# A change to a kernel

A Trainium2 kernel in Tile. Each change is traced through the code before it is run; then its result is given, and at the end why.

## The inputs

The reference program's inputs, by name, type and shape:

~~~text
x: float32 [8, 256, 32, 32]
L0_conv_ln_w: float32 [4, 256]
L0_conv_ln_b: float32 [4, 256]
L0_conv_in_proj_w: float32 [4, 1024, 256]
L0_conv_conv_w: float32 [4, 512, 4]
L0_conv_conv_b: float32 [4, 512]
L0_conv_x_proj_w: float32 [4, 48, 512]
L0_conv_dt_proj_w: float32 [4, 512, 16]
L0_conv_dt_proj_b: float32 [4, 512]
L0_conv_A_log: float32 [4, 512, 16]
L0_conv_D: float32 [4, 512]
L0_conv_out_proj_w: float32 [4, 256, 512]
L0_conv_se_w1: float32 [64, 256]
L0_conv_se_b1: float32 [64]
L0_conv_se_w2: float32 [256, 64]
L0_conv_se_b2: float32 [256]
L0_conv_bn_w: float32 [256]
L0_conv_bn_b: float32 [256]
L1_conv_w_proj: float32 [256, 768]
L1_conv_b_proj: float32 [768]
L1_conv_w_out: float32 [256, 256]
L1_conv_b_out: float32 [256]
L2_conv_Wq: float32 [256, 256]
L2_conv_bq: float32 [256]
L2_conv_Wk: float32 [256, 256]
L2_conv_bk: float32 [256]
L2_conv_Wv: float32 [256, 256]
L2_conv_bv: float32 [256]
L2_conv_gamma: float32 [1]
L3_conv_Wq: float32 [256, 256]
L3_conv_bq: float32 [256]
L3_conv_Wk: float32 [256, 256]
L3_conv_bk: float32 [256]
L3_conv_Wv: float32 [256, 256]
L3_conv_bv: float32 [256]
L3_conv_Wo: float32 [256, 256]
L3_conv_bo: float32 [256]
~~~

## The kernel

This version passes the check below.

~~~python
import math
from contextlib import ExitStack
from itertools import chain
import numpy as np
import concourse.bass as bass
import concourse.tile as tile
from concourse import mybir
from concourse._compat import with_exitstack
from concourse.masks import make_identity
F32 = mybir.dt.float32
AF = mybir.ActivationFunctionType
ALU = mybir.AluOpType
AX = mybir.AxisListType
PSUM = bass.MemoryType.PSUM
DRAM = bass.MemoryType.DRAM
P = 128
B, C, HW = 8, 256, 1024
CT = C // P
T = 512
NCH = HW // T
NL, DI, DS, DTR, K = 4, 512, 16, 16, 4
DT = DI // P
NG = 2
TT = HW // P
H = P // 2
NB = T // P
NGR = DS // NG
X_B, X_C, XP = 32, 96, 112
V_CW, V_CB, V_DB, V_AL, V_D, V_LW, V_LB, V_N = 0, 16, 20, 24, 88, 92, 94, 96
G_SEB2, G_BNW, G_BNB, G_BQ1, G_BK1, G_BO1, G_BQ2, G_BK2, G_BQ3, G_BK3, G_BO3, G_N = range(0, 24, 2)
def mamba_phase(tc, ctx, a, spill, ident, gvec, stats):
    nc = tc.nc
    cst = ctx.enter_context(tc.tile_pool(name="m_cst", bufs=1))
    wp = ctx.enter_context(tc.tile_pool(name="m_w", bufs=1))
    wk1 = ctx.enter_context(tc.tile_pool(name="m_wk1", bufs=1))
    wk2 = ctx.enter_context(tc.tile_pool(name="m_wk2", bufs=2))
    wk5 = ctx.enter_context(tc.tile_pool(name="m_wk5", bufs=5))
    wk3 = ctx.enter_context(tc.tile_pool(name="m_wk3", bufs=3))
    dgp = ctx.enter_context(tc.tile_pool(name="m_dg", bufs=NGR + 3))
    dap = ctx.enter_context(tc.tile_pool(name="m_da", bufs=8))
    drp = ctx.enter_context(tc.tile_pool(name="m_dr", bufs=3, space=DRAM))
    ps_b = ctx.enter_context(tc.tile_pool(name="m_psb", bufs=2, space=PSUM))
    ps_y = ctx.enter_context(tc.tile_pool(name="m_psy", bufs=1, space=PSUM))
    ps_m = ctx.enter_context(tc.tile_pool(name="m_psm", bufs=2, space=PSUM))
    mean_w = cst.tile([P, P], F32, name="mean_w")
    nc.gpsimd.memset(mean_w, 1.0 / C)
    eps = cst.tile([P, 1], F32, name="eps")
    nc.gpsimd.memset(eps, 1e-5)
    twin = cst.tile([P, H], F32, name="twin")
    for r in range(2):
        nc.vector.tensor_copy(twin[r * H:(r + 1) * H, :], ident[r * H:(r + 1) * H, r * H:(r + 1) * H])
    se1 = cst.tile([P, CT, 64], F32, name="se1")
    nc.sync.dma_start(se1, a["se_w1"])
    se2 = cst.tile([64, C], F32, name="se2")
    nc.sync.dma_start(se2, a["se_w2"])
    seb1 = cst.tile([64, 1], F32, name="seb1")
    nc.sync.dma_start(seb1, a["se_b1"])
    def weights(l):
        w = {}
        v = w["vec"] = wp.tile([P, V_N], F32, name=f"vec{l}", tag="vec", bufs=2)
        nc.sync.dma_start(v, a["m_vec"][l])
        w["in"] = wp.tile([P, CT, 2 * DI], F32, name=f"win{l}", tag="win")
        nc.sync.dma_start(w["in"], a["m_in"][l])
        w["x"] = wp.tile([P, DT, XP], F32, name=f"wx{l}", tag="wx")
        nc.sync.dma_start(w["x"], a["m_x"][l])
        w["dt"] = wp.tile([H + DTR, DI], F32, name=f"wdt{l}", tag="wdt")
        for r in range(2):
            nc.sync.dma_start(w["dt"][r * H:r * H + DTR, :], a["m_dt"][l])
        w["A"] = wp.tile([P, DT * DS], F32, name=f"A{l}", tag="A", bufs=2)
        nc.scalar.activation(w["A"], v[:, V_AL:V_AL + DT * DS], AF.Exp)
        nc.vector.tensor_scalar_mul(w["A"], w["A"], -1.0)
        w["cd"] = wp.tile([P, DT * K, H], F32, name=f"cd{l}", tag="cd")
        for j in range(DT * K):
            nc.gpsimd.tensor_scalar_mul(w["cd"][:, j, :], twin, v[:, V_CW + j:V_CW + j + 1])
        w["dd"] = wp.tile([P, DT, H], F32, name=f"dd{l}", tag="dd", bufs=2)
        for j in range(DT):
            nc.gpsimd.tensor_scalar_mul(w["dd"][:, j, :], twin, v[:, V_D + j:V_D + j + 1])
        ps = ps_m.tile([P, T], F32, name=f"pib{l}", tag="mm")
        for e in range(2 * DT):
            for k in range(CT):
                nc.tensor.matmul(ps[:, e:e + 1], lhsT=w["in"][:, k, e * P:(e + 1) * P], rhs=v[:, V_LB + k:V_LB + k + 1],
                                 start=(k == 0), stop=(k == CT - 1))
        w["ib"] = wp.tile([P, 2 * DT], F32, name=f"ib{l}", tag="ib")
        nc.vector.tensor_copy(w["ib"], ps[:, :2 * DT])
        for k in range(CT):
            nc.vector.tensor_scalar_mul(w["in"][:, k, :], w["in"][:, k, :], v[:, V_LW + k:V_LW + k + 1])
        return w
    def out_weights(l, w):
        w["out"] = wp.tile([P, DT, C], F32, name=f"wo{l}", tag="wo")
        nc.sync.dma_start(w["out"], a["m_out"][l])
    def exp_ln_table():
        tc.keep_in_program_order(nc.scalar.preload_act_table_set("natural_log_exp_and_others"))
    def tokens(t):
        return t.rearrange("p (b h t) -> p h b t", h=2, b=NB)
    def halves(t):
        return t.rearrange("p (h b t) -> p h b t", h=2, b=NB)
    def inward(s):
        l, u, b, c, st = s["l"], s["name"], s["b"], s["c"], s["st"]
        w = s["w"] = layers[l]
        x = load_x(s, "x")
        pmu = ps_m.tile([P, T], F32, name=f"pmu{u}", tag="mm")
        for k in range(CT):
            nc.tensor.matmul(pmu, lhsT=mean_w, rhs=x[:, k, :], start=(k == 0), stop=(k == CT - 1))
        xn = wk1.tile([P, CT, T], F32, name=f"xn{u}", tag="xn")
        nc.vector.tensor_tensor(xn, x, pmu.unsqueeze(1).to_broadcast([P, CT, T]), ALU.subtract)
        sq = wk1.tile([P, CT, T], F32, name=f"sq{u}", tag="sq")
        nc.scalar.activation(sq, xn, AF.Square)
        yield
        pvar = ps_m.tile([P, T], F32, name=f"pvar{u}", tag="mm")
        for k in range(CT):
            nc.tensor.matmul(pvar, lhsT=mean_w, rhs=sq[:, k, :], start=(k == 0), stop=(k == CT - 1))
        rstd = sq[:, 0, :]
        nc.scalar.activation(rstd, pvar, AF.Ln, bias=eps)
        nc.scalar.activation(rstd, rstd, AF.Exp, scale=-0.5)
        nc.vector.tensor_tensor(xn, xn, rstd.unsqueeze(1).to_broadcast([P, CT, T]), ALU.mult)
        yield
        def in_proj(e):
            ps = ps_m.tile([P, T], F32, name=f"pin{u}_{e}", tag="mm")
            for k in range(CT):
                nc.tensor.matmul(ps, lhsT=w["in"][:, k, e * P:(e + 1) * P], rhs=xn[:, k, :],
                                 start=(k == 0), stop=(k == CT - 1))
            return ps
        if c == 0:
            st["tail"] = [wk2.tile([P, 2, K - 1], F32, name=f"tail{u}_{q}", tag=f"tail{q}") for q in range(DT // 2)]
        s["xin"] = []
        for q in range(DT // 2):
            xr = wk1.tile([P, 2, K - 1 + T], F32, name=f"xr{u}_{q}", tag="xr")
            if c == 0:
                nc.gpsimd.memset(xr[:, :, 0:K - 1], 0.0)
            else:
                nc.gpsimd.tensor_copy(xr[:, :, 0:K - 1], st["tail"][q])
            for e in range(2):
                j = 2 * q + e
                ps = in_proj(j)
                nc.scalar.activation(xr[:, e, K - 1:], ps, AF.Identity, bias=w["ib"][:, j:j + 1])
                yield
            pcs = [ps_m.tile([P, T], F32, name=f"pc{u}_{q}_{r}", tag="mm") for r in range(2)]
            for k in range(K):
                for r in range(2):
                    for e in range(2):
                        j = 2 * q + e
                        nc.tensor.matmul(pcs[r][e * H:(e + 1) * H, :], lhsT=w["cd"][r * H:(r + 1) * H, j * K + k, :],
                                         rhs=xr[r * H:(r + 1) * H, e, k:k + T], start=(k == 0), stop=(k == K - 1))
            xin = wk5.tile([P, 2, T], F32, name=f"xin{u}_{q}", tag="xin")
            for r in range(2):
                nc.scalar.activation(xin[:, r, :], pcs[r], AF.Identity, bias=w["vec"][:, V_CB + 2 * q + r:V_CB + 2 * q + r + 1])
            s["xin"].append(xin)
            if c == 0:
                nc.gpsimd.tensor_copy(st["tail"][q], xr[:, :, T:T + K - 1])
            yield
        sz = s["sz"] = wk3.tile([P, DT, T], F32, name=f"sz{u}", tag="sz")
        for e in range(DT):
            ps = in_proj(DT + e)
            nc.scalar.activation(sz[:, e, :], ps, AF.Identity, bias=w["ib"][:, DT + e:DT + e + 1])
            if e < DT - 1:
                yield
        for q in range(DT // 2):
            nc.scalar.activation(s["xin"][q], s["xin"][q], AF.Silu)
        nc.scalar.activation(sz, sz, AF.Silu)
        exp_ln_table()
        if s["last"] and l + 1 < NL:
            more_weights(l + 1)
        yield
    def onward(s):
        w, u, xin = s["w"], s["name"], s["xin"]
        def col(i):
            return w["vec"][:, i:i + 1]
        pp = ps_m.tile([P, T], F32, name=f"pp{u}", tag="mm")
        for i in range(DT):
            nc.tensor.matmul(pp[:XP, :], lhsT=w["x"][:, i, :], rhs=xin[i // 2][:, i % 2, :], start=(i == 0), stop=(i == DT - 1))
        proj = wk1.tile([XP, T], F32, name=f"proj{u}", tag="proj")
        nc.scalar.copy(tokens(proj), halves(pp[:XP, :]))
        cd = s["cd"] = drp.tile([DS, T], F32, name=f"cdr{u}", tag="cdr")
        for h in range(2):
            nc.sync.dma_start(halves(cd)[:, h], tokens(proj[X_C:X_C + DS, :])[:, h])
        yield
        pb = ps_m.tile([P, NB, DS], F32, name=f"pb{u}", tag="mm")
        for k in range(NB):
            nc.tensor.transpose(pb[:, k, :], proj[X_B:X_B + DS, k * P:(k + 1) * P], ident[X_B:X_B + DS, X_B:X_B + DS])
        bt = s["bt"] = wk2.tile([P, NB, DS], F32, name=f"bt{u}", tag="bt")
        nc.scalar.copy(bt, pb)
        s["dt"], s["dtxT"], s["dg"] = [], [], []
        for q in range(DT // 2):
            dt = wk3.tile([P, 2, T], F32, name=f"dt{u}_{q}", tag="dt")
            s["dt"].append(dt)
            e = wk1.tile([P, 2, T], F32, name=f"e{u}_{q}", tag="e")
            for r in range(2):
                i = 2 * q + r
                pd = ps_m.tile([P, T], F32, name=f"pd{u}_{i}", tag="mm")
                nc.tensor.matmul(pd, lhsT=w["dt"][r * H:r * H + DTR, i * P:(i + 1) * P], rhs=tokens(proj[r * H:r * H + DTR, :]),
                                 start=True, stop=True)
                nc.scalar.activation(e[:, r, :], pd, AF.Abs, bias=col(V_DB + i))
                nc.scalar.activation(dt[:, r, :], pd, AF.Relu, bias=col(V_DB + i))
            nc.scalar.activation(e, e, AF.Exp, scale=-1.0)
            yield
            one = wk1.tile([P, 2, T], F32, name=f"one{u}_{q}", tag="dtx")
            nc.scalar.activation(one, e, AF.Identity, bias=1.0)
            ln = wk1.tile([P, 2, T], F32, name=f"ln{u}_{q}", tag="sq")
            nc.scalar.activation(ln, one, AF.Ln)
            nc.vector.scalar_tensor_tensor(e, one, 1.0, e, ALU.subtract, ALU.subtract)
            nc.vector.tensor_tensor(dt, dt, e, ALU.subtract)
            nc.vector.tensor_tensor(dt, dt, ln, ALU.add)
            yield
        for q in range(DT // 2):
            dtx = wk1.tile([P, 2, T], F32, name=f"dtx{u}_{q}", tag="dtx")
            for i in range(2):
                nc.gpsimd.tensor_tensor(tokens(dtx[:, i, :]), halves(s["dt"][q][:, i, :]), halves(xin[q][:, i, :]), ALU.mult)
            dtxT = wk3.tile([P, 2, NB, P], F32, name=f"dtxT{u}_{q}", tag="dtxT")
            s["dtxT"].append(dtxT)
            yield
            for i in range(2):
                pt = ps_m.tile([P, NB, P], F32, name=f"pt{u}_{q}_{i}", tag="mm")
                for k in range(NB):
                    nc.tensor.transpose(pt[:, k, :], dtx[:, i, k * P:(k + 1) * P], ident)
                nc.scalar.copy(dtxT[:, i, :, :], pt)
            yield
    def diagonal(s):
        g, bt = len(s["dg"]), s["bt"]
        dg = dgp.tile([P, NB, H, NG], F32, name=f"dg{s['name']}_{g}", tag="dg")
        nc.gpsimd.tensor_tensor(dg, twin.unsqueeze(1).unsqueeze(3).to_broadcast([P, NB, H, NG]),
                                bt[:, :, NG * g:NG * (g + 1)].unsqueeze(2).to_broadcast([P, NB, H, NG]), ALU.mult)
        s["dg"].append(dg)
    def load_x(s, what):
        x = wk2.tile([P, CT, T], F32, name=f"{what}{s['name']}", tag="x")
        b, c = s["b"], s["c"]
        src = a["x"][b].rearrange("(k p) t -> p k t", p=P)[:, :, c * T:(c + 1) * T] if s["l"] == 0 else spill[b][c]
        nc.sync.dma_start(x, src)
        return x
    def outward(s):
        w, u, b, c, st = s["w"], s["name"], s["b"], s["c"], s["st"]
        x = load_x(s, "xo")
        for m in range(CT):
            po = ps_m.tile([P, T], F32, name=f"po{u}_{m}", tag="mm")
            for i in range(DT):
                nc.tensor.matmul(po, lhsT=w["out"][:, i, m * P:(m + 1) * P], rhs=s["sz"][:, i, :],
                                 start=(i == 0), stop=(i == DT - 1))
                if i == 1:
                    yield
            nc.vector.tensor_tensor(x[:, m, :], po, x[:, m, :], ALU.add)
            if m == 0:
                yield
        nc.sync.dma_start(spill[b][c], x)
        if s["l"] < NL - 1:
            return
        if c == 0:
            st["sm"] = wk2.tile([P, NCH, CT], F32, name=f"sm{b}", tag="sm")
        nc.vector.tensor_reduce(st["sm"][:, c, :], x, AX.X, ALU.add)
        yield
        if c < NCH - 1:
            return
        p1 = ps_m.tile([P, T], F32, name=f"se1_{b}", tag="mm")
        for k in range(CT * NCH):
            nc.tensor.matmul(p1[:64, 0:1], lhsT=se1[:, k % CT, :], rhs=st["sm"][:, k // CT, k % CT:k % CT + 1],
                             start=(k == 0), stop=(k == CT * NCH - 1))
        g1 = wk2.tile([64, 1], F32, name=f"g1_{b}", tag="g1")
        nc.scalar.activation(g1, p1[:64, 0:1], AF.Relu, scale=1.0 / HW, bias=seb1)
        yield
        p2 = ps_m.tile([P, T], F32, name=f"se2_{b}", tag="mm")
        for m in range(CT):
            nc.tensor.matmul(p2[:, m:m + 1], lhsT=se2[:, m * P:(m + 1) * P], rhs=g1, start=True, stop=True)
        g2 = wk2.tile([P, CT], F32, name=f"g2_{b}", tag="g2")
        nc.vector.tensor_tensor(g2, p2[:, :CT], gvec[:, G_SEB2:G_SEB2 + CT], ALU.add)
        nc.scalar.activation(g2, g2, AF.Sigmoid)
        exp_ln_table()
        yield
        for h in range(NCH):
            y = x if h == c else wk1.tile([P, CT, T], F32, name=f"sx{b}_{h}", tag="dtx")
            if h != c:
                nc.sync.dma_start(y, spill[b][h])
            r = wk1.tile([P, CT, T], F32, name=f"res{b}_{h}", tag="e")
            nc.sync.dma_start(r, a["x"][b].rearrange("(k p) t -> p k t", p=P)[:, :, h * T:(h + 1) * T])
            for m in range(CT):
                nc.vector.scalar_tensor_tensor(y[:, m, :], y[:, m, :], g2[:, m:m + 1], r[:, m, :], ALU.mult, ALU.add)
                nc.vector.bn_stats(stats[:, m, (b * NCH + h) * 6:(b * NCH + h + 1) * 6], y[:, m, :])
            nc.sync.dma_start(spill[b][h], y)
            yield
    def forced(s, q, g, i):
        bx = ps_b.tile([P, T, NG], F32, name=f"bx{s['name']}_{q}_{g}_{i}", tag="bx")
        for k in range(NB):
            for h in range(2):
                for r in range(2):
                    t = h * (T // 2) + k * H
                    nc.tensor.matmul(bx[r * H:(r + 1) * H, t:t + H, :], lhsT=s["dtxT"][q][h * H:(h + 1) * H, i, k, r * H:(r + 1) * H],
                                     rhs=s["dg"][g][h * H:(h + 1) * H, k, :, :], start=True, stop=True)
        return bx
    def decays(s, q, g):
        das = []
        for i in range(2):
            for j in range(NG):
                da = dap.tile([P, T], F32, name=f"da{s['name']}_{q}_{g}_{i}_{j}", tag="da")
                nn = (2 * q + i) * DS + NG * g + j
                nc.scalar.activation(da, s["dt"][q][:, i, :], AF.Exp, scale=s["w"]["A"][:, nn:nn + 1])
                das.append(da)
        return das
    def summed(s, q, g, j, h):
        if g == 0 and j == 0:
            s["y"] = [ps_y.tile([P, T], F32, name=f"y{s['name']}_{q}_{r}", tag=f"y{r}") for r in range(2)]
            for r in range(2):
                for i in range(2):
                    nc.tensor.matmul(s["y"][r][i * H:(i + 1) * H, :], lhsT=s["w"]["dd"][r * H:(r + 1) * H, 2 * q + i, :],
                                     rhs=s["xin"][q][r * H:(r + 1) * H, i, :], start=True, stop=False)
        for r in range(2):
            for i in range(2):
                nc.tensor.matmul(s["y"][r][i * H:(i + 1) * H, :], lhsT=twin[r * H:(r + 1) * H, :], rhs=h[r * H:(r + 1) * H, i, j, :],
                                 start=False, stop=(g == NGR - 1 and j == NG - 1))
    def gate(s, q):
        for r in range(2):
            z = s["sz"][:, 2 * q + r, :]
            nc.vector.tensor_tensor(z, s["y"][r], z, ALU.mult)
    units = []
    for l in range(NL):
        for b in range(B):
            st = {}
            for c in range(NCH):
                units.append({"l": l, "b": b, "c": c, "st": st, "name": f"{l}_{b}_{c}", "last": (b, c) == (B - 1, NCH - 1)})
    steps = [(s, q, g) for s in units for q in range(DT // 2) for g in range(NGR)]
    per_unit = len(steps) // len(units)
    das, cts, hs = {}, {}, {}
    def ahead(i):
        if i >= len(steps):
            return
        s, q, g = steps[i]
        ct = cts[i] = wk3.tile([P, NG, T], F32, name=f"ct{s['name']}_{q}_{g}", tag="ct")
        nc.sync.dma_start(ct, s["cd"][NG * g:NG * (g + 1), :].partition_broadcast(P))
        das[i] = decays(s, q, g)
    def state(i, k, bx):
        s, q, g = steps[i]
        if k == 0:
            hs[i] = wk3.tile([P, 2, NG, T], F32, name=f"h{s['name']}_{q}_{g}", tag="h")
        c, st = s["c"], s["st"]
        if c == 0 and "h" not in st:
            st["h"] = wk2.tile([P, DT // 2, NGR, 2, NG], F32, name=f"hc{s['name']}", tag="hc")
        for j in range(NG):
            init = 0.0 if c == 0 else st["h"][:, q, g, k, j:j + 1]
            nc.vector.tensor_tensor_scan(hs[i][:, k, j, :], das[i][2 * k + j], bx[:, :, j], init, ALU.mult, ALU.add)
    def product(i):
        s, q, g = steps[i]
        h = hs[i]
        if s["c"] < NCH - 1:
            nc.scalar.copy(s["st"]["h"][:, q, g, :, :], h[:, :, :, T - 1])
        nc.gpsimd.tensor_tensor(h, h, cts.pop(i).unsqueeze(1).to_broadcast([P, 2, NG, T]), ALU.mult)
        del das[i]
    layers = []
    def more_weights(l):
        layers.append(weights(l))
    def run(what):
        for _ in what:
            pass
    more_weights(0)
    run(inward(units[0]))
    run(onward(units[0]))
    for _ in range(NGR):
        diagonal(units[0])
    run(inward(units[1]))
    out_weights(0, layers[0])
    LAG, AHEAD = 2, 2
    for i in range(AHEAD):
        ahead(i)
    AT = ((inward, 2, (0, 1, 2, 3, 5, 6, 8, 9, 11, 12, 13, 14)), (onward, 1, (1, 3, 5, 7, 8, 9, 10, 11, 12)),
          (outward, -1, (3, 4, 6, 7, 9, 10, 11, 12, 13)))
    DIAGONALS = (4, 5, 6, 10, 11, 12, 13, 14)
    side = {}
    for i in range(len(steps) + LAG):
        n, at = divmod(i, per_unit)
        if i < len(steps):
            ahead(i + AHEAD)
            bxs = [forced(*steps[i], k) for k in range(2)]
            for k in range(2):
                state(i, k, bxs[k])
            product(i)
        if i >= LAG:
            s, q, g = steps[i - LAG]
            for j in range(NG):
                summed(s, q, g, j, hs[i - LAG])
            del hs[i - LAG]
            if g == NGR - 1:
                gate(s, q)
        if n == len(units):
            continue
        for what, d, when in AT:
            if not 0 <= n + d < len(units) or at not in when:
                continue
            if at == when[0]:
                side[what] = what(units[n + d])
            next(side[what], None)
            if at == when[-1]:
                run(side.pop(what))
                if what == outward and "out" not in units[n]["w"]:
                    out_weights(units[n]["l"], units[n]["w"])
        if at in DIAGONALS and n + 1 < len(units):
            diagonal(units[n + 1])
    run(outward(units[-1]))
ATT_W = ("wq1", "wk1", "wv1", "wo1", "wq2", "wk2", "wv2", "wq3", "wk3", "wv3", "wo3")
def bn_scale(nc, cst, gvec, stats):
    eps = cst.tile([P, 1], F32, name="eps2")
    nc.gpsimd.memset(eps, 1e-5)
    mv = cst.tile([P, CT, 2], F32, name="mv")
    bsc = cst.tile([P, CT], F32, name="bsc")
    for m in range(CT):
        nc.vector.bn_aggr(mv[:, m, :], stats[:, m, :])
    nc.scalar.activation(bsc, mv[:, :, 1], AF.Ln, bias=eps)
    nc.scalar.activation(bsc, bsc, AF.Exp, scale=-0.5)
    nc.vector.tensor_tensor(bsc, bsc, gvec[:, G_BNW:G_BNW + CT], ALU.mult)
    return mv, bsc
LAG = {1: 3, 2: 2}
BESIDE = {(0, 1): 13, (1, 3): 49, (1, 1): 50, (3, 3): 16, (3, 0): 4}
def attention_phase(tc, ctx, a, spill, ident, gvec, stats, out, top):
    nc = tc.nc
    cst = ctx.enter_context(tc.tile_pool(name="f_cst", bufs=1))
    xp = ctx.enter_context(tc.tile_pool(name="f_x", bufs=4))
    qp = ctx.enter_context(tc.tile_pool(name="f_q", bufs=3))
    kp = ctx.enter_context(tc.tile_pool(name="f_k", bufs=2))
    pp = ctx.enter_context(tc.tile_pool(name="f_p", bufs=6))
    zp = ctx.enter_context(tc.tile_pool(name="f_z", bufs=3))
    l2 = ctx.enter_context(tc.tile_pool(name="f_l2", bufs=2))
    sp = ctx.enter_context(tc.tile_pool(name="f_s", bufs=2))
    ps_s = ctx.enter_context(tc.tile_pool(name="f_pss", bufs=2, space=PSUM))
    ps_o = ctx.enter_context(tc.tile_pool(name="f_pso", bufs=4, space=PSUM))
    def load(name, shape, src):
        t = cst.tile(shape, F32, name=name)
        nc.sync.dma_start(t, src)
        return t
    w = {k: load(k, [P, CT, C], a[k]) for k in ATT_W if k not in ("wq2", "wk2")}
    pe = load("pe", [P, CT, HW], a["pe"])
    bv = {n: load(f"bv{n}", [P, C], a[f"bv{n}"].partition_broadcast(P)) for n in (1, 2, 3)}
    gamma = load("gamma", [P, 1], a["gamma"].partition_broadcast(P))
    ones = cst.tile([P, 64], F32, name="ones")
    nc.gpsimd.memset(ones, 1.0)
    ok = cst.tile([P, T], F32, name="ok")
    nc.gpsimd.memset(ok, 1.0)
    mv, bsc = bn_scale(nc, cst, gvec, stats)
    def gcol(i):
        return gvec[:, i:i + 1]
    rows = [load(k, [P, CT, C], a[k]) for k in ("wq2_rows", "wk2_rows")]
    w["wq2"] = cst.tile([P, CT, C], F32, name="wqk2")
    bias2 = cst.tile([P, CT], F32, name="bias2")
    for m in range(CT):
        ps = ps_o.tile([P, T], F32, name=f"wqk2_{m}", tag="o")
        for k in range(CT):
            nc.tensor.matmul(ps[:, :C], lhsT=rows[0][:, k, m * P:(m + 1) * P], rhs=rows[1][:, k, :],
                             start=(k == 0), stop=(k == CT - 1))
        nc.vector.tensor_copy(w["wq2"][:, m, :], ps[:, :C])
        ps = ps_o.tile([P, T], F32, name=f"bias2_{m}", tag="o")
        for k in range(CT):
            nc.tensor.matmul(ps[:, :1], lhsT=rows[1][:, k, m * P:(m + 1) * P], rhs=gcol(G_BQ2 + k),
                             start=(k == 0), stop=(k == CT - 1))
        nc.vector.tensor_copy(bias2[:, m:m + 1], ps[:, :1])
    def project(name, wt, m, x, half):
        ps = ps_o.tile([P, T], F32, name=name, tag="o")
        for k in range(CT):
            nc.tensor.matmul(ps, lhsT=wt[:, k, m * P:(m + 1) * P], rhs=x[:, k, half * T:(half + 1) * T],
                             start=(k == 0), stop=(k == CT - 1))
        return ps
    def qkv(n, b, x, bq, bk, s):
        u = f"{n}_{b}"
        q = s["q"] = qp.tile([P, CT, HW], F32, name=f"fq{u}", tag="q")
        k = s["k"] = kp.tile([P, CT, HW], F32, name=f"fk{u}", tag="k") if bk is not None else None
        v = s["v"] = qp.tile([P, TT, C], F32, name=f"fv{u}", tag="v")
        for m in range(CT):
            for dst, wn, bias in ((q, "wq", bq), (k, "wk", bk)):
                if dst is None:
                    continue
                for half in range(2):
                    ps = project(f"f{wn}{u}_{m}_{half}", w[f"{wn}{n}"], m, x, half)
                    nc.vector.tensor_scalar(dst[:, m, half * T:(half + 1) * T], ps, bias[:, m:m + 1], None, ALU.add)
                    yield
        for t in range(0, TT, 2):
            ps = ps_o.tile([P, 2, C], F32, name=f"fwv{u}_{t}", tag="o")
            for j in range(2):
                for kc in range(CT):
                    nc.tensor.matmul(ps[:, j, :], lhsT=x[:, kc, (t + j) * P:(t + j + 1) * P], rhs=w[f"wv{n}"][:, kc, :],
                                     start=(kc == 0), stop=(kc == CT - 1))
            nc.vector.tensor_tensor(v[:, t:t + 2, :], ps, bv[n].unsqueeze(1).to_broadcast([P, 2, C]), ALU.add)
            yield
    def heads(n, b, s, D, scale):
        u = f"{n}_{b}"
        q, k, v = s["q"], s["k"], s["v"]
        pairs = P // D // 2
        steps = [(m, half, kt) for m in range(CT) for half in range(2) for kt in range(TT)]
        probs, acc = {}, {}
        def weights(i):
            m, half, kt = steps[i]
            scs = [ps_s.tile([P, 2, T], F32, name=f"fs{u}_{i}_{j}", tag="s") for j in range(pairs)]
            for h in range(2 * pairs):
                r = h * D
                nc.tensor.matmul(scs[h // 2][:, h % 2, :], lhsT=k[r:r + D, m, kt * P:(kt + 1) * P], rhs=q[r:r + D, m, half * T:(half + 1) * T],
                                 start=True, stop=True)
            ps = probs[i] = []
            for j in range(pairs):
                p = pp.tile([P, 2, T], F32, name=f"fp{u}_{i}_{j}", tag="p")
                nc.scalar.activation(p, scs[j], AF.Exp, scale=scale)
                ps.append(p)
        def product(i):
            m, half, kt = steps[i]
            if kt == 0:
                acc["o"] = ps_o.tile([P, T], F32, name=f"fo{u}_{m}_{half}", tag="o")
                acc["z"] = [zp.tile([P, 2, T], F32, name=f"fz{u}_{m}_{half}_{j}", tag="z") for j in range(pairs)]
            ps = probs[i]
            for h in range(2 * pairs):
                r = h * D
                nc.tensor.matmul(acc["o"][r:r + D, :], lhsT=v[:, kt, m * P + r:m * P + r + D], rhs=ps[h // 2][:, h % 2, :],
                                 start=(kt == 0), stop=(kt == TT - 1))
            if kt:
                for j in range(pairs):
                    add = nc.gpsimd.tensor_tensor if j else nc.vector.tensor_tensor
                    add(acc["z"][j], acc["z"][j] if kt > 1 else probs[i - 1][j], ps[j], ALU.add)
                del probs[i - 1]
        def divide(i):
            m, half, kt = steps[i]
            if kt < TT - 1:
                return
            del probs[i]
            z = ps_o.tile([P, T], F32, name=f"fzs{u}_{m}_{half}", tag="o")
            for h in range(2 * pairs):
                r = h * D
                nc.tensor.matmul(z[r:r + D, :], lhsT=ones[:, :D], rhs=acc["z"][h // 2][:, h % 2, :], start=True, stop=True)
            rec = sp.tile([P, T], F32, name=f"frec{u}_{m}_{half}", tag="rec")
            nc.vector.reciprocal(rec, z)
            nc.vector.tensor_tensor(q[:, m, half * T:(half + 1) * T], acc["o"], rec, ALU.mult)
            for op, bound in ((ALU.is_le, 1e25), (ALU.is_ge, 1e-37)):
                f = sp.tile([P, T], F32, name=f"fok{u}_{m}_{half}_{bound}", tag="f")
                nc.gpsimd.tensor_scalar(f, rec, bound, None, op)
                nc.gpsimd.tensor_tensor(ok, ok, f, ALU.mult)
        lag = LAG[pairs]
        for i in range(len(steps) + lag + 1):
            if i < len(steps):
                weights(i)
            if 0 <= i - lag - 1:
                divide(i - lag - 1)
            if lag <= i < len(steps) + lag:
                product(i - lag)
            yield
    def residual(b, x, s):
        for m in range(CT):
            for half in range(2):
                sl = slice(half * T, (half + 1) * T)
                ps = project(f"fpo1_{b}_{m}_{half}", w["wo1"], m, s["q"], half)
                nc.vector.scalar_tensor_tensor(x[:, m, sl], ps, gcol(G_BO1 + m), x[:, m, sl], ALU.add, ALU.add)
                yield
    def output(b, s):
        for m in range(CT):
            for half in range(2):
                sl = slice(half * T, (half + 1) * T)
                ps = project(f"fpo3_{b}_{m}_{half}", w["wo3"], m, s["q"], half)
                y = sp.tile([P, T], F32, name=f"fy3_{b}_{m}_{half}", tag="y")
                nc.vector.tensor_scalar(y, ps, gcol(G_BO3 + m), None, ALU.add)
                nc.sync.dma_start(out[b, m * P:(m + 1) * P, sl], y)
                yield
    def layer2(b, x):
        s = {}
        yield from qkv(2, b, x, bias2, None, s)
        q, v = s["q"], s["v"]
        for t in range(TT):
            u = f"{b}_{t}"
            sc = ps_s.tile([P, 2, T], F32, name=f"fs2{u}", tag="s")
            for half in range(2):
                for m in range(CT):
                    nc.tensor.matmul(sc[:, half, :], lhsT=q[:, m, t * P:(t + 1) * P], rhs=x[:, m, half * T:(half + 1) * T],
                                     start=(m == 0), stop=(m == CT - 1))
            e = l2.tile([P, 1], F32, name=f"fe2{u}", tag="e")
            nc.vector.tensor_reduce(e, sc, AX.XY, ALU.min)
            p = l2.tile([P, HW], F32, name=f"fp2{u}", tag="p2")
            z = l2.tile([P, 1], F32, name=f"fz2{u}", tag="z")
            nc.scalar.activation(p, sc.rearrange("p h t -> p (h t)"), AF.Exp, bias=e, scale=-1.0, accum_out=z)
            yield
            rz = l2.tile([P, 1], F32, name=f"frz2{u}", tag="rz")
            nc.vector.reciprocal(rz, z)
            dg = l2.tile([P, P], F32, name=f"fdg2{u}", tag="dg")
            nc.vector.tensor_scalar(dg, ident, rz, gamma, ALU.mult, ALU.mult)
            pt = l2.tile([P, TT, P], F32, name=f"fpt2{u}", tag="pt")
            for g in range(2):
                ps = ps_o.tile([P, TT // 2, P], F32, name=f"ft2{u}_{g}", tag="o")
                for j in range(TT // 2):
                    kt = g * TT // 2 + j
                    nc.tensor.matmul(ps[:, j, :], lhsT=p[:, kt * P:(kt + 1) * P], rhs=dg, start=True, stop=True)
                nc.vector.tensor_copy(pt[:, g * TT // 2:(g + 1) * TT // 2, :], ps)
            yield
            po = ps_o.tile([P, CT, P], F32, name=f"fo2{u}", tag="o")
            for m in range(CT):
                for kt in range(TT):
                    nc.tensor.matmul(po[:, m, :], lhsT=v[:, kt, m * P:(m + 1) * P], rhs=pt[:, kt, :],
                                     start=(kt == 0), stop=(kt == TT - 1))
            nc.vector.tensor_tensor(s["q"][:, :, t * P:(t + 1) * P], po, x[:, :, t * P:(t + 1) * P], ALU.add)
            yield
        nc.gpsimd.tensor_tensor(x, s["q"], pe, ALU.add)
        yield
    xs = {}
    def begin(b, s):
        x = xs[b] = xp.tile([P, CT, HW], F32, name=f"fx{b}", tag="x")
        for h in range(NCH):
            nc.sync.dma_start(x[:, :, h * T:(h + 1) * T], spill[b][h])
        for m in range(CT):
            nc.vector.tensor_scalar(x[:, m, :], x[:, m, :], mv[:, m, 0:1], bsc[:, m:m + 1], ALU.subtract, ALU.mult)
            nc.vector.tensor_scalar(x[:, m, :], x[:, m, :], gcol(G_BNB + m), None, ALU.add)
        yield
        yield from qkv(1, b, x, gvec[:, G_BQ1:G_BQ1 + CT], gvec[:, G_BK1:G_BK1 + CT], s)
    order = [(1, 0)]
    for b in range(B):
        order += [(1, b + 1)] if b + 1 < B else []
        order += [(3, b)]
    state = {o: {} for o in order}
    def beside(i):
        if i:
            n, b = order[i - 1]
            if n == 1:
                yield from residual(b, xs[b], state[1, b])
                yield from layer2(b, xs[b])
            else:
                yield from output(b, state[3, b])
        if i + 1 < len(order):
            n, b = order[i + 1]
            if n == 1:
                yield from begin(b, state[1, b])
            else:
                yield from qkv(3, b, xs[b], gvec[:, G_BQ3:G_BQ3 + CT], gvec[:, G_BK3:G_BK3 + CT], state[3, b])
    for _ in begin(0, state[1, 0]):
        pass
    for i, (n, b) in enumerate(order):
        side = beside(i)
        D = 64 if n == 1 else 32
        count = CT * 2 * TT
        work = BESIDE[(order[i - 1][0] if i else 0, order[i + 1][0] if i + 1 < len(order) else 0)]
        done = 0
        for g, _ in enumerate(heads(n, b, state[n, b], D, D ** -0.5)):
            while done * count < work * (g + 1):
                next(side, None)
                done += 1
        for _ in side:
            pass
    for _ in output(B - 1, state[3, B - 1]):
        pass
    low = cst.tile([P, 1], F32, name="low")
    nc.vector.tensor_reduce(low, ok, AX.X, ALU.min)
    ps = ps_o.tile([P, T], F32, name="fcount", tag="o")
    nc.tensor.matmul(ps[0:1, 0:1], lhsT=low, rhs=ones[:, 0:1], start=True, stop=True)
    nc.vector.tensor_scalar(top, ps[0:1, 0:1], P - 0.5, None, ALU.is_lt)
def general_attention(tc, ctx, a, spill, ident, gvec, stats, out):
    nc = tc.nc
    xp = ctx.enter_context(tc.tile_pool(name="a_x", bufs=2))
    cst = ctx.enter_context(tc.tile_pool(name="a_cst", bufs=1))
    qp = ctx.enter_context(tc.tile_pool(name="a_q", bufs=1))
    pp = ctx.enter_context(tc.tile_pool(name="a_p", bufs=3))
    tp = ctx.enter_context(tc.tile_pool(name="a_t", bufs=2))
    sp = ctx.enter_context(tc.tile_pool(name="a_s", bufs=2))
    ps_s = ctx.enter_context(tc.tile_pool(name="a_pss", bufs=2, space=PSUM))
    ps_t = ctx.enter_context(tc.tile_pool(name="a_pst", bufs=2, space=PSUM))
    ps_o = ctx.enter_context(tc.tile_pool(name="a_pso", bufs=2, space=PSUM))
    def load(name, shape, src):
        t = cst.tile(shape, F32, name=name)
        nc.sync.dma_start(t, src)
        return t
    w = {k: load("g_" + k, [P, CT, C], a[k]) for k in ATT_W}
    pe = load("g_pe", [P, CT, HW], a["pe"])
    bv = {n: load(f"g_bv{n}", [P, C], a[f"bv{n}"].partition_broadcast(P)) for n in (1, 2, 3)}
    gamma = load("g_gamma", [P, 1], a["gamma"].partition_broadcast(P))
    ones = cst.tile([P, P], F32, name="g_ones")
    nc.gpsimd.memset(ones, 1.0)
    mv, bsc = bn_scale(nc, cst, gvec, stats)
    def gcol(i):
        return gvec[:, i:i + 1]
    def project(name, wt, m, x, half):
        ps = ps_o.tile([P, T], F32, name=name, tag="o")
        for k in range(CT):
            nc.tensor.matmul(ps, lhsT=wt[:, k, m * P:(m + 1) * P], rhs=x[:, k, half * T:(half + 1) * T],
                             start=(k == 0), stop=(k == CT - 1))
        return ps
    def attention(n, b, x, gq, gk, heads, scale, op, finish):
        u = f"{n}_{b}"
        D = C // heads
        q = qp.tile([P, CT, HW], F32, name=f"q{u}", tag="q")
        k = qp.tile([P, CT, HW], F32, name=f"k{u}", tag="k")
        for m in range(CT):
            for half in range(2):
                sl = slice(half * T, (half + 1) * T)
                ps = project(f"pq{u}_{m}_{half}", w[f"wq{n}"], m, x, half)
                nc.vector.tensor_scalar(q[:, m, sl], ps, gcol(gq + m), scale, ALU.add, ALU.mult)
                ps = project(f"pk{u}_{m}_{half}", w[f"wk{n}"], m, x, half)
                nc.scalar.activation(k[:, m, sl], ps, AF.Identity, bias=gcol(gk + m))
        va = qp.tile([P, TT, heads, 2 * D if 2 * D <= P else D], F32, name=f"va{u}", tag="va")
        if 2 * D <= P:
            nc.gpsimd.memset(va[:, :, :, D:], 1.0)
        for t in range(TT):
            ps = ps_o.tile([P, T], F32, name=f"pv{u}_{t}", tag="o")
            for kc in range(CT):
                nc.tensor.matmul(ps[:, :C], lhsT=x[:, kc, t * P:(t + 1) * P], rhs=w[f"wv{n}"][:, kc, :],
                                 start=(kc == 0), stop=(kc == CT - 1))
            nc.vector.tensor_tensor(va[:, t, :, :D], ps[:, :C].rearrange("p (h d) -> p h d", h=heads),
                                    bv[n].rearrange("p (h d) -> p h d", h=heads), ALU.add)
        def operands(h):
            if D > P:
                return [(q[:, m, :], k[:, m, :]) for m in range(CT)]
            r = h * D % P
            return [(q[r:r + D, h * D // P, :], k[r:r + D, h * D // P, :])]
        def weights(h, t):
            s = ps_s.tile([P, HW], F32, name=f"s{u}_{h}_{t}", tag="s")
            qk = operands(h)
            for half in range(2):
                for j, (qj, kj) in enumerate(qk):
                    nc.tensor.matmul(s[:, half * T:(half + 1) * T], lhsT=qj[:, t * P:(t + 1) * P],
                                     rhs=kj[:, half * T:(half + 1) * T], start=(j == 0), stop=(j == len(qk) - 1))
            e = sp.tile([P, 1], F32, name=f"e{u}_{h}_{t}", tag="e", bufs=4)
            nc.vector.tensor_reduce(e, s, AX.X, op, negate=(op == ALU.max))
            p = pp.tile([P, HW], F32, name=f"p{u}_{h}_{t}", tag="p")
            nc.scalar.activation(p, s, AF.Exp, bias=e, scale=1.0 if op == ALU.max else -1.0)
            return p
        def turn(h, t, p, pt):
            for g in range(2):
                ps = ps_t.tile([P, TT // 2, P], F32, name=f"t{u}_{h}_{t}_{g}", tag="t")
                for j in range(TT // 2):
                    kt = g * TT // 2 + j
                    nc.tensor.transpose(ps[:, j, :], p[:, kt * P:(kt + 1) * P], ident)
                qc = t % (TT // 2) * P
                copy = nc.scalar.copy if g else nc.vector.tensor_copy
                copy(pt[:, g * TT // 2:(g + 1) * TT // 2, qc:qc + P], ps)
        def product(h, half, pt):
            def accumulate(name, rows, lhsT):
                o = ps_o.tile([P, T], F32, name=name, tag="o")
                for kt in range(TT):
                    nc.tensor.matmul(o[:rows, :], lhsT=lhsT(kt), rhs=pt[:, kt, :], start=(kt == 0), stop=(kt == TT - 1))
                return o
            name = f"o{u}_{h}_{half}"
            if 2 * D <= P:
                o = accumulate(name, 2 * D, lambda kt: va[:, kt, h, :])
                finish(h, half, [o[:D, :]], o[D:2 * D, :])
            else:
                sums = accumulate(name, P, lambda kt: ones)
                finish(h, half, [accumulate(f"{name}_{m}", P, lambda kt: va[:, kt, 0, m * P:(m + 1) * P]) for m in range(CT)], sums)
        steps = [(h, t) for h in range(heads) for t in range(TT)]
        ps_, pts = {}, {}
        for i in range(len(steps) + 2):
            if i < len(steps):
                ps_[i] = weights(*steps[i])
            if 0 <= i - 1 < len(steps):
                h, t = steps[i - 1]
                half = t // (TT // 2)
                if t % (TT // 2) == 0:
                    pts[h, half] = tp.tile([P, TT, T], F32, name=f"pt{u}_{h}_{half}", tag="pt")
                turn(h, t, ps_.pop(i - 1), pts[h, half])
            if i >= 2:
                h, t = steps[i - 2]
                half = t // (TT // 2)
                if t % (TT // 2) == TT // 2 - 1:
                    product(h, half, pts.pop((h, half)))
    def normalized(n, b, heads, res):
        D = C // heads
        def finish(h, half, os, sums):
            sl = slice(half * T, (half + 1) * T)
            rec = sp.tile([D, T], F32, name=f"rec{n}_{b}_{h}_{half}", tag="rec")
            nc.vector.reciprocal(rec, sums)
            r = h * D % P
            nc.vector.tensor_tensor(res[r:r + D, h * D // P, sl], os[0], rec, ALU.mult)
        return finish
    def layer1(b, x):
        res = qp.tile([P, CT, HW], F32, name=f"res1_{b}", tag="res")
        attention(1, b, x, G_BQ1, G_BK1, 4, 64 ** -0.5, ALU.max, normalized(1, b, 4, res))
        for m in range(CT):
            for half in range(2):
                sl = slice(half * T, (half + 1) * T)
                ps = project(f"po1_{b}_{m}_{half}", w["wo1"], m, res, half)
                nc.vector.scalar_tensor_tensor(x[:, m, sl], ps, gcol(G_BO1 + m), x[:, m, sl], ALU.add, ALU.add)
    def layer2(b, x):
        def finish(h, half, os, sums):
            sl = slice(half * T, (half + 1) * T)
            rec = sp.tile([P, T], F32, name=f"rec2_{b}_{half}", tag="rec")
            nc.vector.reciprocal(rec, sums)
            for m in range(CT):
                t = sp.tile([P, T], F32, name=f"t2_{b}_{half}_{m}", tag="t")
                nc.vector.tensor_tensor(t, os[m], rec, ALU.mult)
                nc.vector.scalar_tensor_tensor(x[:, m, sl], t, gamma, x[:, m, sl], ALU.mult, ALU.add)
        attention(2, b, x, G_BQ2, G_BK2, 1, 1.0, ALU.min, finish)
    def layer3(b, x):
        nc.gpsimd.tensor_tensor(x, x, pe, ALU.add)
        res = qp.tile([P, CT, HW], F32, name=f"res3_{b}", tag="res")
        attention(3, b, x, G_BQ3, G_BK3, 8, 32 ** -0.5, ALU.max, normalized(3, b, 8, res))
        for m in range(CT):
            for half in range(2):
                sl = slice(half * T, (half + 1) * T)
                ps = project(f"po3_{b}_{m}_{half}", w["wo3"], m, res, half)
                y = sp.tile([P, T], F32, name=f"y3_{b}_{m}_{half}", tag="t")
                nc.scalar.activation(y, ps, AF.Identity, bias=gcol(G_BO3 + m))
                nc.sync.dma_start(out[b, m * P:(m + 1) * P, sl], y)
    for b in range(B):
        x = xp.tile([P, CT, HW], F32, name=f"gx{b}", tag="x")
        for h in range(NCH):
            nc.sync.dma_start(x[:, :, h * T:(h + 1) * T], spill[b][h])
        for m in range(CT):
            nc.vector.tensor_scalar(x[:, m, :], x[:, m, :], mv[:, m, 0:1], bsc[:, m:m + 1], ALU.subtract, ALU.mult)
            nc.vector.tensor_scalar(x[:, m, :], x[:, m, :], gcol(G_BNB + m), None, ALU.add)
        layer1(b, x)
        layer2(b, x)
        layer3(b, x)
@with_exitstack
def tile_kernel(ctx: ExitStack, tc: tile.TileContext, a, out):
    nc = tc.nc
    top = ctx.enter_context(tc.tile_pool(name="top", bufs=1))
    ident = top.tile([P, P], F32, name="ident")
    make_identity(nc, ident)
    gvec = top.tile([P, G_N], F32, name="gvec")
    nc.sync.dma_start(gvec, a["g_vec"])
    stats = top.tile([P, CT, B * NCH * 6], F32, name="stats")
    flag = top.tile([1, 1], mybir.dt.int32, name="flag")
    dr = ctx.enter_context(tc.tile_pool(name="spill", bufs=1, space=DRAM))
    spill = [[dr.tile([P, CT, T], F32, name=f"spill{b}_{c}") for c in range(NCH)] for b in range(B)]
    with ExitStack() as phase:
        mamba_phase(tc, phase, a, spill, ident, gvec, stats)
    with ExitStack() as phase:
        attention_phase(tc, phase, a, spill, ident, gvec, stats, out, flag)
    again = nc.values_load(flag[0:1, 0:1], min_val=0, max_val=1, skip_runtime_bounds_check_because="it is written by a comparison")
    with tc.If(again > 0):
        with ExitStack() as phase:
            general_attention(tc, phase, a, spill, ident, gvec, stats, out)
def position_encoding():
    c, h, w = C, 32, 32
    d = c // 2
    div = np.exp(np.arange(0.0, d, 2, dtype=np.float32) * np.float32(-(math.log(10000.0) / d)))
    pw = np.arange(w, dtype=np.float32)[:, None] * div
    ph = np.arange(h, dtype=np.float32)[:, None] * div
    pe = np.zeros((c, h, w), np.float32)
    pe[0:d:2] = np.sin(pw).T[:, None, :]
    pe[1:d:2] = np.cos(pw).T[:, None, :]
    pe[d::2] = np.sin(ph).T[:, :, None]
    pe[d + 1::2] = np.cos(ph).T[:, :, None]
    return pe.reshape(CT, P, HW).transpose(1, 0, 2)
def layout(i):
    i = {k: np.asarray(v) for k, v in i.items()}
    m = {k[8:]: v for k, v in i.items() if k.startswith("L0_conv_")}
    def lhs(w):
        *lead, o, n = w.shape
        w = w.reshape(*lead, o, n // P, P)
        return np.moveaxis(w, (-1, -2, -3), (-3, -2, -1))
    def vec(v):
        return np.moveaxis(v.reshape(*v.shape[:-1], -1, P), -1, -2)
    def tiles(w):
        L, n, k = w.shape
        return w.reshape(L, n // P, P, k).transpose(0, 2, 1, 3).reshape(L, P, -1)
    swap = np.arange(DI).reshape(DT // 2, 2, 2, H).transpose(0, 2, 1, 3).reshape(DI)
    m["conv_w"] = m["conv_w"][:, swap]
    m["in_proj_w"] = np.concatenate([m["in_proj_w"][:, swap], m["in_proj_w"][:, DI + swap]], axis=1)
    m["out_proj_w"] = m["out_proj_w"][:, :, swap]
    xw = np.zeros((NL, XP, DI), np.float32)
    for at, n in ((0, 0), (X_B, DTR), (H, 0), (X_C, DTR + DS)):
        xw[:, at:at + 16] = m["x_proj_w"][:, n:n + 16]
    wp1 = i["L1_conv_w_proj"].reshape(C, 4, 3, 64).transpose(2, 0, 1, 3).reshape(3, CT, P, C).transpose(0, 2, 1, 3)
    bp1 = i["L1_conv_b_proj"].reshape(4, 3, 64).transpose(1, 0, 2).reshape(3, C)
    return {
        "x": i["x"].reshape(B, C, HW),
        "m_vec": np.concatenate(
            [tiles(m["conv_w"]), vec(m["conv_b"]), vec(m["dt_proj_b"]), tiles(m["A_log"]), vec(m["D"]), vec(m["ln_w"]), vec(m["ln_b"])], axis=2
        ),
        "m_in": lhs(m["in_proj_w"]),
        "m_x": lhs(xw),
        "m_dt": m["dt_proj_w"].transpose(0, 2, 1),
        "m_out": lhs(m["out_proj_w"]),
        "se_w1": lhs(m["se_w1"]),
        "se_b1": m["se_b1"][:, None],
        "se_w2": m["se_w2"].T,
        "g_vec": np.concatenate(
            [vec(v) for v in (m["se_b2"], m["bn_w"], m["bn_b"], bp1[0], bp1[1], i["L1_conv_b_out"], i["L2_conv_bq"], i["L2_conv_bk"],
                              i["L3_conv_bq"], i["L3_conv_bk"], i["L3_conv_bo"])], axis=1
        ),
        "wq1": wp1[0],
        "wk1": wp1[1],
        "wv1": wp1[2],
        "bv1": bp1[2].reshape(1, C),
        "wo1": i["L1_conv_w_out"].reshape(CT, P, C).transpose(1, 0, 2),
        **{f"w{x}2": lhs(i[f"L2_conv_W{x}"]) for x in "qkv"},
        "bv2": i["L2_conv_bv"].reshape(1, C),
        **{f"w{x}2_rows": i[f"L2_conv_W{x}"].reshape(CT, P, C).transpose(1, 0, 2) for x in "qk"},
        "gamma": i["L2_conv_gamma"].reshape(1, 1),
        **{f"w{x}3": lhs(i[f"L3_conv_W{x}"]) for x in "qkvo"},
        "bv3": i["L3_conv_bv"].reshape(1, C),
        "pe": position_encoding(),
    }
def kernel(**inputs):
    import concourse.bacc as bacc
    from concourse.bass_utils import run_bass_kernel_spmd
    nc = bacc.Bacc("TRN2", target_bir_lowering=False, num_devices=1)
    arrays = {f"in_{k}": np.ascontiguousarray(v) for k, v in layout(inputs).items()}
    a = {k[3:]: nc.dram_tensor(k, v.shape, F32, kind="ExternalInput").ap() for k, v in arrays.items()}
    out = nc.dram_tensor("out", (B, C, HW), F32, kind="ExternalOutput").ap()
    with tile.TileContext(nc) as tc:
        tile_kernel(tc, a, out)
    r = run_bass_kernel_spmd(nc, [arrays], core_ids=[0])
    return r.results[0]["out"].reshape(B, C, 32, 32)
~~~

## The check

Each version is built for the chip and then run in the instruction-level simulator with its race detector on. The run must end, and the outputs must be finite and agree with the reference within bounds. A version can fail by a data race, a semaphore race, a deadlock, NaN or inf, wrong values, a read of memory that it has not written, or a refusal by the build. The simulator fills memory that was never written with NaN and refuses most reads of bytes that still belong to an earlier tile. Tile gives a tile its slot at its first write; tiles of one tag take their slots in the order in which the code first writes them, while other ready work may be reordered; a deadlock over slots is found when the kernel is built.

## Change 1, to the kernel above

~~~diff
--- before.py
+++ after.py
@@ -28,8 +28,20 @@
 X_B, X_C, XP = 32, 96, 112
 V_CW, V_CB, V_DB, V_AL, V_D, V_LW, V_LB, V_N = 0, 16, 20, 24, 88, 92, 94, 96
 G_SEB2, G_BNW, G_BNB, G_BQ1, G_BK1, G_BO1, G_BQ2, G_BK2, G_BQ3, G_BK3, G_BO3, G_N = range(0, 24, 2)
+class InOrder:
+    def __init__(self, tc, engine):
+        self.tc, self.engine = tc, engine
+    def __getattr__(self, name):
+        def call(*args, **kwargs):
+            return self.tc.keep_in_program_order(getattr(self.engine, name)(*args, **kwargs))
+        return call
+class Engines:
+    def __init__(self, tc):
+        nc = tc.nc
+        self.tensor, self.vector, self.scalar, self.gpsimd = (InOrder(tc, e) for e in (nc.tensor, nc.vector, nc.scalar, nc.gpsimd))
+        self.sync = nc.sync
 def mamba_phase(tc, ctx, a, spill, ident, gvec, stats):
-    nc = tc.nc
+    nc = Engines(tc)
     cst = ctx.enter_context(tc.tile_pool(name="m_cst", bufs=1))
     wp = ctx.enter_context(tc.tile_pool(name="m_w", bufs=1))
     wk1 = ctx.enter_context(tc.tile_pool(name="m_wk1", bufs=1))
@@ -89,7 +101,7 @@
         w["out"] = wp.tile([P, DT, C], F32, name=f"wo{l}", tag="wo")
         nc.sync.dma_start(w["out"], a["m_out"][l])
     def exp_ln_table():
-        tc.keep_in_program_order(nc.scalar.preload_act_table_set("natural_log_exp_and_others"))
+        nc.scalar.preload_act_table_set("natural_log_exp_and_others")
     def tokens(t):
         return t.rearrange("p (b h t) -> p h b t", h=2, b=NB)
     def halves(t):
@@ -109,10 +121,9 @@
         pvar = ps_m.tile([P, T], F32, name=f"pvar{u}", tag="mm")
         for k in range(CT):
             nc.tensor.matmul(pvar, lhsT=mean_w, rhs=sq[:, k, :], start=(k == 0), stop=(k == CT - 1))
-        rstd = sq[:, 0, :]
-        nc.scalar.activation(rstd, pvar, AF.Ln, bias=eps)
-        nc.scalar.activation(rstd, rstd, AF.Exp, scale=-0.5)
-        nc.vector.tensor_tensor(xn, xn, rstd.unsqueeze(1).to_broadcast([P, CT, T]), ALU.mult)
+        nc.scalar.activation(pvar, pvar, AF.Ln, bias=eps)
+        nc.scalar.activation(pvar, pvar, AF.Exp, scale=-0.5)
+        nc.vector.tensor_tensor(xn, xn, pvar.unsqueeze(1).to_broadcast([P, CT, T]), ALU.mult)
         yield
         def in_proj(e):
             ps = ps_m.tile([P, T], F32, name=f"pin{u}_{e}", tag="mm")
~~~

### Trace

1. The diff, in order.
   - Hunk 1 adds `InOrder` and `Engines`. Every tensor, vector, scalar and gpsimd call made through them passes through `tc.keep_in_program_order`. `sync` stays the plain engine. In `mamba_phase`, `nc` becomes `Engines(tc)`, so it touches the order of every compute instruction there, and so every pool tag.
   - Hunk 2: `exp_ln_table` drops its own wrapper, since the proxy now supplies it.
   - Hunk 3: the `rstd` view of `sq` (SBUF, tag `sq`) is replaced by in-place work in `pvar` (PSUM, tag `mm`, 2 slots, one bank).

2. Hunk 3, legality. `pvar` is [128, 512] F32, 2048 bytes, one bank. ScalarE may read and write PSUM with a 4-byte dtype. The multiply `xn, xn, pvar...to_broadcast` has one PSUM tensor input, and the Trainium skill's PSUM page allows VectorE at most one. The bytes are written by the `pvar` matmul before `AF.Ln` reads them, all of `pvar`'s uses come before the `yield`, and Tile orders the three engines. This closes.

3. Hunk 2 and the proxy's names. `nc.scalar.preload_act_table_set` goes through `InOrder.__getattr__`, which wraps the returned instruction exactly as the removed line did. Inside `mamba_phase` only `nc.tensor`, `nc.vector`, `nc.scalar`, `nc.gpsimd` and `nc.sync` are used, and all five exist on `Engines`. This closes.

4. The consequence of hunk 1. Each compute engine now follows code order, while DMAs on `sync` may still move. A tile's first write that finds no free slot therefore stalls everything later on its engine. Every tag has to be checked for a release that sits later in code on a stalled chain.

5. Schedule. `per_unit` = 2 × 8 = 16. Within one step the code order is `ahead(i + 2)`, `forced(i)`, `state(i)`, `product(i)`, `summed(i - 2)`, then `inward`, `onward`, `outward`.
   - Inward resumes at 0,1,2,3,5,6,8,9,11,12,13,14: pmu 0, pvar 1, xr/in_proj 2 and 3, pcs 5, in_proj 6 and 8, pcs 9, sz e=0..3 at 11..14.
   - Onward resumes at 1,3,5,7,8,9,10,11,12: proj 1, pb and pd 3, `one` 5, pd 7, `one` 8, dtx q=0 9, its transposes 10, dtx q=1 11, its transposes 12.
   - Outward resumes at 3,4,6,7,9,10,11,12,13.

6. Tag `mm`, 2 slots: does a half-built `po` starve `pcs`, which needs both slots at once? `po` is open from 3 to 4 and from 6 to 7. `pcs` runs at 5 and 9. At 7, onward's `pd` tiles come before `po` finishes, but each `pd` is drained by two scalar activations before the next, and the pool takes any free slot. One slot suffices. This closes.

7. Tags h, ct, dtxT. h(i) is first written with h(i-1) and h(i-2) live: 3 tiles, 3 slots. ct(i+2) is written with two live: 3 of 3. dtxT q=1 is written at 12, when unit n's q=0 was last read by `forced` at 7: 3 of 3. These close.

8. Tag `da`, 8 slots, 4 tiles per step. At step i, das of i and i+1 fill all 8. The first `AF.Exp` of `ahead(i + 2)` needs a slot that only the scans of step i release. So at the head of each step ScalarE waits for VectorE's `tensor_tensor_scan` of that same step. Those scans need `forced(i)` from TensorE, which needs the 2 `bx` slots freed by step i-1's scans. Ordinarily this moves, but it ties ScalarE to VectorE's position.

9. Tag `sq`, 1 slot: sq is live at 0 and 1, `ln` only within 5 and within 8. Tags xn and xr: each is read out before its next first write. `x`, 2 slots: `xo` lives from 3 to 12 at most, the inward x only at 0. These close.

10. Tag `dtx`, 1 slot: users are `one` (5, 8), `dtx` q=0 (9 to 10), `dtx` q=1 (written at 11, read at 12), and, in the last layer, outward's `sx`. When does `sx` come? With l = 3 and c = 1, the yields of outward are: po m=0 half 3, m=0 end 4, m=1 half 6, reduce 7, se1 9, se2 10, h=0 11, h=1 12. At h=0, `y = x if h == c else wk1.tile(... tag="dtx")` makes a new tile, so `sx` is wanted at step 11, after onward at 11 wrote `dtx` q=1.

11. Can that stall be waited out? First case: unit (3, 0, 1) is index 49, so n = 50; onward works on 51 and inward on 52, both below 64.
    - Step 11, sync: the DMA into `sx` waits for the release of dtx q=1, whose last readers are the q=1 transposes of step 12.
    - Step 11, VectorE: `scalar_tensor_tensor(y[:, m, :], ...)` waits for that DMA. VectorE stays here.
    - Step 12, ScalarE: `decays` for step 14 needs a da slot. Steps 12 and 13 hold all 8, and step 12's scans lie behind the stalled VectorE instruction. ScalarE stays here.
    - Step 12, TensorE: `forced` runs, since step 11's scans preceded the stall; `summed` of step 10 runs, since `product` of step 10 is done. No gate falls here (gates are at 9 and 1).
    - Step 12, TensorE, inward: `in_proj` for sz e=1 takes one mm slot. Its activation is on ScalarE after the stalled `decays`, so the slot is held.
    - Step 12, TensorE, onward: `pt` i=0 takes the other mm slot and its four transposes run. Its `nc.scalar.copy(dtxT...)` is also behind the stall, so that slot is held too.
    - `pt` i=1 finds no mm slot. Its transposes read `dtx[:, 1, ...]`, so dtx q=1 is not released.

12. Is there an escape? mm's two slots at step 12: sz e=0's tile was drained at step 11, because step 11's decays waited only on step 11's scans, which precede the stall. So exactly two are free, and e=1 and pt i=0 take them. Only pt i=1 would complete the reads, and it needs ScalarE. ScalarE needs VectorE's scans; VectorE needs the `sx` DMA; the DMA needs pt i=1. The cycle is complete. Before the change VectorE could run step 12's scans ahead of the `sx` work and ScalarE could drain mm; the new ordering removes both ways out.

13. Weights at a layer change: `wx` and `wdt` have one slot and their DMAs wait for onward of the layer's last unit, but those DMAs are on free `sync`, and nothing in `weights` computes from them. This closes.

14. Weighing. Hunks 2 and 3 hold up. Hunk 1 makes a certain circular wait over tags dtx, da and mm at n = 50, step 12, on every schedule that respects the kept order. It is a slot deadlock, expected to be met when the kernel is built, before any value is computed. The remaining doubt is how strictly `keep_in_program_order` binds, as its body is not printed.

Verdict before the run: it deadlocks (chance of passing: 7 in 100).

### Result

The version deadlocked.

~~~text
DeadlockException: Deadlock detected!
Tile xo3_1_0_60579 (needed by I-60580, InstDMACopy from kernel.py::238) is waiting for a slot of tag 'x' of pool 'm_wk2' (bufs=2); all of that tag's slots are held by x3_2_1_60344, xo3_0_1_59376.
Tile res0_1_60084 (needed by I-60085, InstDMACopy from kernel.py::282) is waiting for a slot of tag 'e' of pool 'm_wk1' (bufs=1); all of that tag's slots are held by res0_0_60000.
Tile sx0_0_59998 (needed by I-59999, InstDMACopy from kernel.py::280) is waiting for a slot of tag 'dtx' of pool 'm_wk1' (bufs=1); all of that tag's slots are held by dtx3_1_1_1_59994.
Tile ct3_1_0_1_7_60093 (needed by I-60094, InstDMACopy from kernel.py::335) is waiting for a slot of tag 'ct' of pool 'm_wk3' (bufs=3); all of that tag's slots are held by ct3_1_0_1_4_59844, ct3_1_0_1_5_59930, ct3_1_0_1_6_60009.
Tile da3_1_0_1_6_0_0_60011 (needed by I-60012, InstActivation from kernel.py::36) is waiting for a slot of tag 'da' of pool 'm_da' (bufs=8); all of that tag's slots are held by da3_1_0_1_4_0_0_59846, da3_1_0_1_4_0_1_59848, da3_1_0_1_4_1_0_59850, da3_1_0_1_4_1_1_59852, da3_1_0_1_5_0_0_59932, da3_1_0_1_5_0_1_59934, da3_1_0_1_5_1_0_59936, da3_1_0_1_5_1_1_59938.
Tile pt3_1_1_1_1_60078 (needed by I-60079, InstMatmult from kernel.py::36) is waiting for a slot of tag 'mm' of pool 'm_psm' (bufs=2); all of that tag's slots are held by pin3_2_0_5_60068, pt3_1_1_1_0_60072.
If the tiles on a line above must be live at the same time, raise bufs= for their tag or give some of them another tag.
  line 892, in kernel: with tile.TileContext(nc) as tc:
~~~

## Trying a fix

Steps 10 to 12 of the trace found this cycle. The message names it: sx0_0 waits for dtx3_1_1_1_1, pt3_1_1_1_1 for an `mm` slot, da3_1_0_1_6_0_0 for a `da` slot. Only `sx` needs another tag; `sq` is idle at position 11.

~~~diff
--- before.py
+++ after.py
@@ -276,5 +276,5 @@
         yield
         for h in range(NCH):
-            y = x if h == c else wk1.tile([P, CT, T], F32, name=f"sx{b}_{h}", tag="dtx")
+            y = x if h == c else wk1.tile([P, CT, T], F32, name=f"sx{b}_{h}", tag="sq")
             if h != c:
                 nc.sync.dma_start(y, spill[b][h])
~~~

The last `ln` is read at position 8 and the next `sq` is written at position 0 of the next unit, so `sx` finds its slot free at 11 and VectorE passes on. The `sq` tiles have the same 4096 bytes per partition, so space is unchanged. `res` in tag `e` is likewise clear after 8. The risk is a further ordering fault in the last layer or the tail that this deadlock hid; layers 0 to 2 had already been scheduled. Chance of passing: 88 in 100.

The patched version passed the check.

The patched version passed, not run on a chip. The ring is cured: `sx` leaves the `dtx` slot, and every pinned engine stays pinned. In the text before the patch, "dtx3_1_1_1_1" should read `dtx3_1_1_1`. What is given up: the next unit's `sq` at position 0 now waits for the `sx` store. Resuming outward's last three parts after position 12 is another place to mend, untested. The PSUM and table hunks were not tested alone.

## Why change 1 failed

An in-order engine cannot pass an instruction that waits for a slot, whether for its own first write or, as VectorE does here, for a DMA's first write whose data it reads. The reads that would free the slot must therefore not depend on work behind that instruction. The rule comes from the code and the message. In the passing kernel the same lines were safe because later ready scans and copies could overtake the waiting work; `InOrder` removed that.

On a chip. The build stops while the instructions are being ordered, so no program exists and nothing reaches a chip.

The trace in hindsight. Steps 11 and 12 decided it and hold: they follow `sx` through the `da` and `mm` slots back to the transposes that free dtx q=1. Step 9 also holds, and it is what the patched version rests on: `sq` is in use at 0 and 1 and within 5 and 8, so it is free at 11.

Step 14 left open how strictly `keep_in_program_order` binds, its body not being printed. The first result settles that it binds tightly enough for this ring.

To carry over. When a change pins engines to code order, check each tag shared by interleaved generators: if a new tile's first write can find every slot of its tag held, follow what the engines stalled behind it still have to do before a slot is released.
